# A change to a kernel

A Trainium2 kernel in raw Bass. Each change is traced through the code before it is run; then its result is given, and at the end why.

## The inputs

From the reference program:

~~~python
kernel_name = 'mk_gps_d1_gnn_r32_d39d21'
~~~

The reference program's inputs, by name, type and shape:

~~~text
x: float32 [3125, 256]
src: int32 [50000]
dst: int32 [50000]
edge_weight: float32 [50000]
L0_gnn_weight_l: float32 [256, 256]
L0_gnn_bias_l: float32 [256]
L0_gnn_weight_r: float32 [256, 256]
L0_gnn_bias_r: float32 [256]
L0_mix_wq: float32 [256, 256]
L0_mix_wk: float32 [256, 256]
L0_mix_wv: float32 [256, 256]
L0_mix_wo: float32 [256, 256]
L0_mix_bo: float32 [256]
L0_mix_ln_k_g: float32 [64]
L0_mix_ln_k_b: float32 [64]
L0_mix_ln_v_g: float32 [64]
L0_mix_ln_v_b: float32 [64]
L0_ffn_gate_w: float32 [256, 16]
L0_ffn_gate_b: float32 [16]
L0_ffn_w1: float32 [16, 256, 512]
L0_ffn_b1: float32 [16, 512]
L0_ffn_w2: float32 [16, 512, 256]
L0_ffn_b2: float32 [16, 256]
L0_ffn_gamma: float32 [256]
L0_ffn_beta: float32 [256]
~~~

## The kernel

This version passes the check below. Parts that the changes do not touch are left out, as marked.

~~~python
import itertools
from contextlib import ExitStack
import numpy as np
import concourse.bass as bass
from concourse import mybir
ALU = mybir.AluOpType
ACT = mybir.ActivationFunctionType
AX_X = mybir.AxisListType.X
F32 = mybir.dt.float32
I32 = mybir.dt.int32
U32 = mybir.dt.uint32
BF16 = mybir.dt.bfloat16
FP16 = mybir.dt.float16
P = 128
N = 3125
D = 256
DC = D // P
NT = -(-N // P)
TAIL = N - (NT - 1) * P
HEAD = 64
NE = 16
FF = 512
FC = FF // P
EPS = 1e-5
E = 50000
EP = 125
EC = E // EP
PARTS = (40, 60, 100, 100, 100)
PN = len(PARTS)
HB = 10
COL0 = [sum(PARTS[:k]) for k in range(PN)]
GROUPS = [-(-EP * n // (2 * P)) for n in PARTS]
PAIRS = [g + NT - 1 for g in GROUPS]
CODES = [4 * g for g in GROUPS]
# ... lines 35 to 37 left out
LAST_HALF = [2 - (EP * n <= (2 * g - 1) * P) for n, g in zip(PARTS, GROUPS)]
GT, JT = sum(GROUPS), sum(PAIRS)
NGM, NPM, CWM = max(GROUPS), max(PAIRS), max(CODES)
RING, RSP = 16, 8
BIAS16 = 8192.0
assert sum(PARTS) == EC and all(n % HB == 0 for n in PARTS) and HB % 2 == 0 and CWM <= 512 and NPM <= P
TB = 5
TI = NT // TB
MT = (2 * N + NE * (P - 1)) // P
MT += MT % 2
K_ID, K_IOTA, K_VAL = 0, P, P + 64
K_COL, K_TRASH, K_MAIN = K_VAL + NT, K_VAL + NT + 1, K_VAL + NT + 1 + MT
K_ONE, K_CEN, K_MSK, K_END = K_MAIN, K_MAIN + P, K_MAIN + 2 * P, K_MAIN + 3 * P
NMAX = max(PARTS)
H_TRI, H_ONE, H_ROW, H_END = 0, P, 2 * P, 2 * P + 512
K_CODE = K_END + H_END // 2 + NT * P // 2
def packed_table():
    h = np.zeros((P, H_END), np.float32)
    h[:, H_TRI:H_TRI + P] = np.arange(P)[:, None] < np.arange(P)[None, :]
    h[:, H_ONE:H_ONE + P] = 1
    h[:, H_ROW:H_ROW + 512] = np.repeat(np.arange(256), 2)
    top = (h.view(np.uint32) >> 16).astype(np.uint16)
    return np.ascontiguousarray(top).view(np.float32)
def constant_table():
# ... lines 62 to 72 left out
    c[:, K_COL:K_COL + 1] = p
    c[:, K_TRASH:K_TRASH + MT] = 2 * NT * P + p + P * np.arange(MT)
    slots = (p + P * np.arange(NT)[None, :])[:, :, None] + NT * P * np.arange(2)
    codes = np.ascontiguousarray((real[:, :, None] * (slots + int(BIAS16))).reshape(P, 2 * NT).astype(np.uint16)).view(np.float32)
# ... lines 77 to 79 left out
    def __init__(self, tensor, words, at=0):
        self.tensor, self.words, self.at = tensor, words, at
# ... lines 82 to 96 left out
def wait(eng, sem, value):
    if isinstance(value, int) and value <= 0:
        return
    eng.wait_ge(sem, value)
class Chain:
    def __init__(self, eng, sem):
        self.eng, self.sem, self.n, self.base = eng, sem, 0, 0
    def link(self, ins, apart=False):
        self.n += 1
        ins.then_inc(self.sem, 1)
        self.eng.wait_ge(self.sem, self.base + self.n)
        if apart:
            self.eng.nop(nofuse=True)
    def loop(self, start, end, per, body):
        first = self.n
        with self.eng.Fori(start, end) as i:
            self.base, self.n = (i - start) * per + first, 0
            body(i)
            assert self.n == per, (self.n, per)
        self.base, self.n = 0, first + (end - start) * per
    def rounds(self, n, per, body):
        body(0)
        self.loop(1, n, per, body)
def chunked(w):
    return w.rearrange("(c p) n -> p c n", p=P)
class Phase:
    def __init__(self, nc, ctx, tag):
        self.nc, self.ctx, self.tag, self.used = nc, ctx, tag, []
        ctx.callback(self.clear)
    def sb(self, name, shape, dt=F32):
        return self.ctx.enter_context(self.nc.sbuf_tensor(name, [P] + shape, dt))
    def sem(self, name):
        self.used.append(self.nc.alloc_semaphore(f"{self.tag}_{name}"))
        return self.used[-1]
    def clear(self):
        for used in self.used:
            self.nc.gpsimd.sem_clear(used)
            self.nc.release_semaphore(used)
    def sems(self, name, n):
        return [self.sem(f"{name}{k}") for k in range(n)]
LEAD = 6
LATE = 2
BACK = 8
SORT_STEPS = 16
KV_FIRST, KV_EVERY = J0[2] + 2, 6
FOLD = KV_FIRST + KV_EVERY * NT + 2
MIX_FIRST, MIX_EVERY = FOLD + 12, 2
W1_FIRST = FOLD - J0[PN - 1] + 14
assert MIX_FIRST + MIX_EVERY * (NT - 1) + 3 < JT
def halves(k, g):
    return range(LAST_HALF[k] if g == GROUPS[k] - 1 else 2)
LANDINGS = [list(itertools.accumulate(len(halves(k, g)) for k in range(PN) for g in range(GROUPS[k]) if (G0[k] + g) % RING == r))
            for r in range(RING)]
def work_pieces(k):
    return (3 * (PARTS[k + 1] // HB) + 3 if k + 1 < PN else 0) + (SORT_STEPS if k + 2 < PN else 0)
def tile_at(J, first, every):
    i, r = divmod(J - first, every)
    return i if r == 0 and 0 <= i < NT else None
def edge_stage(nc, m):
    with ExitStack() as ctx:
# ... lines 157 to 166 left out
        running, chosen_slot = a.cut([NT * NMAX]), a.cut([NT * NMAX])
        st6, mv, rstd, shift = a.cut([NT, 6]), a.cut([NT, 2]), a.cut([NT]), a.cut([NT])
        bucket, row_of, group_of = (a.cut([EC], BF16) for _ in range(3))
        code = a.cut([4 * EC], BF16)
# ... lines 171 to 188 left out
        before, total, ends, base, floor = (ph.sb(n, [NT]) for n in ("prefix", "bucket_total", "bucket_end", "slot_base", "end_group"))
# ... lines 190 to 194 left out
        hs = m.fetched[:, 3:3 + TB, :, :]
        names = ("consts packed numbers edges cleared wl_loaded w_loaded stats var_ready rooted norm_ready xn_ready xt_psum xt_ready h_psum "
                 "h_ready counted summed quad_ready quad_psum tabled shown placed closed table index_ready link act_link "
                 "arrived free paired added spread_made prepared prep_read kv_psum squared reduced kv_rooted kv_ready "
# ... lines 199 to 201 left out
        w_total = 16 * 15
        pair_tile = [m.bank[b][:, 0:D] for b in (0, 1, 7)]
        place_bank = m.bank[2:4]
        b_kv, b_acc, b_misc = m.bank[4], m.bank[5], m.bank[6]
        b_ks, b_vs = m.bank[5][:, D:D + P], m.bank[5][:, D + P:D + P + DC]
        b_mixed, b_weff, b_mix = m.bank[2], m.bank[3], (m.bank[4], m.bank[6])
        b_t, b_h = m.bank[0:2], m.bank[4:6]
        block = ctx.enter_context(nc.Block())
        @block.sync
        def _(sp):
# ... lines 212 to 223 left out
            for k in range(PN):
                for g in range(GROUPS[k]):
                    G = G0[k] + g
# ... lines 227 to 243 left out
        def _(pool):
            G = nc.gpsimd
# ... lines 246 to 263 left out
        def _(act):
            A = nc.scalar
# ... lines 266 to 280 left out
            def take_root(g):
                act.wait_ge(s["var_ready"], g + 1)
                A.activation(rstd[:, g * TB:(g + 1) * TB], mv[:, g * TB:(g + 1) * TB, 1], ACT.Sqrt,
                             bias=eps_x[:, :]).then_inc(s["rooted"], 1)
            def copy_t(t):
                act.wait_ge(s["xt_psum"], t + 1)
                A.copy(m.xnT[:, t, :], b_t[t % 2][:, 0:D]).then_inc(s["xt_ready"], 1)
            def copy_h(t):
                act.wait_ge(s["h_psum"], t + 1)
                wait(act, h_stored[t % TB], 16 * (t // TB))
                A.copy(hs[:, t % TB, 0, :], b_h[t % 2][:, 0:D]).then_inc(s["h_ready"], 1)
                A.activation(hs[:, t % TB, 1, :], b_h[t % 2][:, 0:D], ACT.Copy, scale=-1.0).then_inc(s["h_ready"], 1)
# ... lines 293 to 300 left out
            act.wait_ge(s["prepared"], 1)
            A.copy(wkv[:, 0, :], m.bank[4][:, :]).then_inc(s["prep_read"], 1)
            A.copy(wkv[:, 1, :], m.bank[5][:, :]).then_inc(s["prep_read"], 1)
            A.copy(woT[:, :, :], m.bank[7][:, :].rearrange("p (c d) -> p c d", c=DC)).then_inc(s["prep_read"], 1)
            place_of = [act.alloc_register(f"group{u}") for u in range(8)]
            bucket_of = [act.alloc_register(f"spread_bucket{u}") for u in range(8)]
# ... lines 307 to 327 left out
            def square(i):
                act.wait_ge(s["kv_psum"], i + 1)
                wait(act, s["reduced"], i)
                A.activation(squares[:, :], b_kv[:, :], ACT.Square).then_inc(s["squared"], 1)
            def kv_root(i):
                act.wait_ge(s["reduced"], i + 1)
                A.activation(root[:, :], ssum[:, :], ACT.Sqrt, bias=eps_kv[:, :]).then_inc(s["kv_rooted"], 1)
# ... lines 335 to 350 left out
        def _(dve):
            V = nc.vector
            c = Chain(dve, s["link"])
            buckets = [dve.alloc_register(f"bucket{u}") for u in range(8)]
            col = m.C[:, K_COL:K_COL + 1]
            def stats(g):
                dve.wait_ge(x_in[g], 32 if g == TI - 1 else 16)
                for t in range(g * TB, (g + 1) * TB):
                    V.bn_stats(st6[:, t, :], m.Y[:, t, :]).then_inc(s["stats"], 1)
                for t in range(g * TB, (g + 1) * TB):
                    dve.wait_ge(s["stats"], t + 1)
                    last = V.bn_aggr(mv[:, t, :], st6[:, t, :])
                last.then_inc(s["var_ready"], 1)
            def factors(g):
                at = slice(g * TB, (g + 1) * TB)
                dve.wait_ge(s["rooted"], g + 1)
                c.link(V.reciprocal(rstd[:, at], rstd[:, at]))
                V.scalar_tensor_tensor(shift[:, at], mv[:, at, 0], -1.0, rstd[:, at], ALU.mult, ALU.mult).then_inc(s["norm_ready"], 1)
            def edges_of(k):
                return slice(COL0[k], COL0[k] + PARTS[k])
            def hot_of(k):
                n = PARTS[k]
                return onehot[e, 0:NT * n].rearrange("p (b t) -> p b t", b=NT), running[e, 0:NT * n].rearrange("p (b t) -> p b t", b=NT)
# ... lines 374 to 387 left out
            def order_part(k):
                dve.wait_ge(s["summed"], k + 1)
                sums = [b_misc[:, at:at + NT * HB].rearrange("p (b t) -> p b t", b=NT) for at in (0, NT * HB)]
                V.tensor_reduce(before[:, :], sums[0], AX_X, ALU.add)
                c.link(V.tensor_reduce(total[:, :], sums[1], AX_X, ALU.add))
                c.link(V.tensor_tensor_scan(ends[:, :], total[:, :], total[:, :], 0.0, ALU.add, ALU.max))
                c.link(V.tensor_tensor(base[:, :], ends[:, :], total[:, :], ALU.subtract))
                c.link(V.tensor_copy(ends_i[:, :], ends[:, :]))
                c.link(V.scalar_tensor_tensor(base[:, :], base[:, :], 1.0, before[:, :], ALU.subtract, ALU.add))
# ... lines 397 to 413 left out
            def pair_numbers(k):
                c.link(V.tensor_scalar(ends_i[:, :], ends_i[:, :], 8, None, ALU.logical_shift_right))
                c.link(V.tensor_copy(floor[:, :], ends_i[:, :]))
                last = slice(0, NT - 1)
                c.link(V.tensor_scalar(over[:, last], floor[:, last], col, None, ALU.is_le))
                c.link(V.tensor_reduce(quad[:, 2:3], over[:, last], AX_X, ALU.add))
                c.link(V.scalar_tensor_tensor(quad[:, 2:3], quad[:, 2:3], float(J0[k] + 1), col, ALU.add, ALU.add))
                c.link(V.tensor_tensor(floor[:, :], floor[:, :], m.iota[:, 0:NT], ALU.add))
                c.link(V.tensor_scalar(over[:, last], floor[:, last], col, None, ALU.is_lt))
                c.link(V.tensor_reduce(quad[:, 0:1], over[:, last], AX_X, ALU.add))
                V.scalar_tensor_tensor(quad[:, 1:2], col, float(G0[k] + 1), quad[:, 0:1], ALU.add, ALU.subtract).then_inc(s["quad_ready"], 1)
            def keep_rows(k):
                dve.wait_ge(s["quad_psum"], k + 1)
                V.tensor_copy(rows[0:1, k, :, :], b_misc[0:1, 0:3 * P].rearrange("p (r j) -> p r j", r=3)).then_inc(s["tabled"], 1)
# ... lines 428 to 441 left out
            def in_pairs(v):
                return v.rearrange("p (q r) -> p q r", r=2)
# ... lines 444 to 485 left out
            def add(k, j):
                J = J0[k] + j
                if j % 8 == 0:
                    dve.wait_ge(s["tabled"], k + 1)
                    dve.load(buckets, rows[0:1, k, 0, j:j + 8])
                at = dve.snap(buckets[j % 8], min_val=0, max_val=NT - 1)
                dve.wait_ge(s["paired"], J + 1)
                wait(dve, s["added"], J)
                wait(dve, s["mix_added"], mixes)
                tile = m.Y[:, bass.ds(at, 1), :]
                V.tensor_tensor(tile, tile, pair_tile[J % 3].unsqueeze(1), ALU.add).then_inc(s["added"], 1)
            def add_mix(i, J):
                dve.wait_ge(s["mix_psum"], i + 1)
                dve.wait_ge(s["added"], J)
                V.tensor_tensor(m.Y[:, i, :], m.Y[:, i, :], b_mix[i % 2][:, 0:D], ALU.add).then_inc(s["mix_added"], 1)
            def reduce_kv(i):
                dve.wait_ge(s["squared"], i + 1)
                wait(dve, s["kv_rooted"], i)
                V.tensor_reduce(ssum[:, :], squares[:, :].rearrange("p (h d) -> p h d", d=HEAD), AX_X,
                                ALU.add).then_inc(s["reduced"], 1)
            def scale_kv(i):
                dve.wait_ge(s["kv_rooted"], i + 1)
                c.link(V.reciprocal(rs[:, :], root[:, :]))
                wait(dve, s["kv_used"], i)
                V.scalar_tensor_tensor(kv[:, :].rearrange("p (h d) -> p h d", d=HEAD),
                                       b_kv[:, :].rearrange("p (h d) -> p h d", d=HEAD), float(HEAD) ** 0.5,
                                       rs[:, :].unsqueeze(2).to_broadcast([P, 8, HEAD]),
                                       ALU.mult, ALU.mult).then_inc(s["kv_ready"], 1)
# ... lines 514 to 562 left out
            for _ in count_part(0):
                pass
            stats(0)
            order_part(0)
            factors(0)
            stats(1)
            slots = slots_of(0)
            for _ in range(5):
                next(slots)
            factors(1)
            for _ in slots:
                pass
            stats(2)
            dve.wait_ge(s["consts"], 16)
            encode(edges_of(0))
            factors(2)
            for q in range(PARTS[0] // HB):
                for _ in show(0, q):
                    pass
                if q + 3 < TI:
                    stats(q + 3)
                    factors(q + 3)
            pair_numbers(0)
# ... lines 586 to 596 left out
            for k in range(PN):
                work, pieces, done = window_work(k), work_pieces(k), 0
                steps = PAIRS[k] - 4 if k else pieces // 2
                for j in range(PAIRS[k]):
                    J = now = J0[k] + j
# ... lines 602 to 626 left out
        def _(pe):
            T = nc.tensor
            arrive = [pe.alloc_register(f"arrive{u}") for u in range(8)]
            def sum_counts(k):
                n = PARTS[k]
                pe.wait_ge(s["counted"], k + 1)
                hot = onehot[e, 0:NT * n].rearrange("p (b t) -> p b t", b=NT)
                for at, w in ((0, tri_h), (NT * HB, ones_h)):
                    for q in range(n // HB):
                        last = T.matmul(b_misc[:, at:at + NT * HB].rearrange("p (b t) -> p b t", b=NT), w[e, :],
                                        hot[:, :, q * HB:(q + 1) * HB], start=(q == 0), stop=(q == n // HB - 1))
                last.then_inc(s["summed"], 1)
            def turn_rows(k):
                pe.wait_ge(s["quad_ready"], k + 1)
                for r in range(3):
                    last = T.transpose(b_misc[0:1, r * P:(r + 1) * P], quad[:, r:r + 1], m.ident)
                last.then_inc(s["quad_psum"], 1)
            def open_places(k):
                wait(pe, s["table"], k)
                for h in range(2):
                    T.matmul(place_bank[h][:, 0:CODES[k]], zero_h[:, 0:P], zero_h[:, 0:CODES[k]], start=True, stop=False)
            def close_places(k):
                for h in range(2):
                    last = T.matmul(place_bank[h][:, 0:CODES[k]], zero_h[:, 0:P], zero_h[:, 0:CODES[k]], start=False, stop=True)
                last.then_inc(s["closed"], 1)
            def place(k, q, lo, hi):
                B = B0[k] + q
# ... lines 654 to 665 left out
            def turn(t):
                pe.wait_ge(s["xn_ready"], t + 1)
                wait(pe, s["xt_ready"], t - 1)
                for x in range(DC):
                    last = T.transpose(b_t[t % 2][:, x * P:(x + 1) * P], xn[:, t % 6, x * P:(x + 1) * P], m.ident)
                last.then_inc(s["xt_psum"], 1)
            def project(t):
                pe.wait_ge(s["xt_ready"], t + 1)
                wait(pe, s["h_ready"], 2 * (t - 1))
                for x in range(DC):
                    last = T.matmul(b_h[t % 2][:, 0:D], m.xnT[:, t, x * P:(x + 1) * P], wl[:, x, :],
                                    start=(x == 0), stop=(x == DC - 1))
                last.then_inc(s["h_psum"], 1)
# ... lines 679 to 695 left out
            for x in range(DC):
                for half, w in enumerate((wk_sb, wv_sb)):
                    for h in range(DC):
                        T.matmul(m.bank[4 + x][:, half * D + h * P:half * D + (h + 1) * P],
                                 w[:, h, x * P:(x + 1) * P], center, start=True, stop=True)
            for o in range(DC):
                for x in range(DC):
                    last = T.transpose(m.bank[7][:, x * D + o * P:x * D + (o + 1) * P],
                                       wo_sb[:, o, x * P:(x + 1) * P], m.ident)
            last.then_inc(s["prepared"], 1)
            turn_rows(1)
            def keys(i):
                if i == 0:
                    T.matmul(b_acc[:, :], zero_h[:, 0:P], zero_h[:, :], start=True, stop=False)
                wait(pe, s["kv_ready"], i)
                for x in range(DC):
                    last = T.matmul(b_kv[:, :], m.xnT[:, i, x * P:(x + 1) * P], wkv[:, x, :], start=(x == 0), stop=(x == DC - 1))
                last.then_inc(s["kv_psum"], 1)
# ... lines 714 to 728 left out
            def mix(i):
                wait(pe, s["mix_added"], i - 1)
                T.matmul(b_mix[i % 2][:, 0:D], ones[0:3, :], bias_rows[0:3, :], start=True, stop=False)
                for x in range(DC):
                    last = T.matmul(b_mix[i % 2][:, 0:D], m.xnT[:, i, x * P:(x + 1) * P], weff[:, x, :],
                                    start=False, stop=(x == DC - 1))
                last.then_inc(s["mix_psum"], 1)
            def add_pair(k, j):
                J = J0[k] + j
# ... lines 738 to 750 left out
            for k in range(PN):
                for j in range(PAIRS[k]):
                    J = J0[k] + j
                    if J == 2:
                        pe.wait_ge(s["prep_read"], 3)
                    add_pair(k, j)
                    for q in range(PARTS[k + 1] // HB) if k + 1 < PN else ():
                        if J == shown_at[k + 1, q] + 1:
                            place(k + 1, q, 0, HB // 2)
                        if J == shown_at[k + 1, q] + 2:
                            place(k + 1, q, HB // 2, HB)
                    if k + 2 < PN and J == counted_at[k + 2] + 1:
                        sum_counts(k + 2)
                    if k + 2 < PN and J == numbered_at[k + 2] + 1:
                        turn_rows(k + 2)
                    if (i := tile_at(J, KV_FIRST, KV_EVERY)) is not None:
                        keys(i)
                    if (i := tile_at(J, KV_FIRST + 5, KV_EVERY)) is not None:
                        accumulate(i)
                    if J == FOLD + 2:
                        pe.wait_ge(s["kv_folded"], 1)
                        for x in range(DC):
                            last = T.matmul(b_mixed[:, x * D:(x + 1) * D], kvT[:, x, :], woT[:, x, :], start=True, stop=True)
                        last.then_inc(s["mixed_psum"], 1)
                    if J == FOLD + 6:
                        pe.wait_ge(s["mixed_ready"], 1)
                        for o in range(DC):
                            for x in range(DC):
                                last = T.matmul(b_weff[:, o * D:(o + 1) * D], wq_sb[:, x, o * P:(o + 1) * P], mixed[:, x, :],
                                                start=(x == 0), stop=(x == DC - 1))
                        last.then_inc(s["weff_psum"], 1)
                    if (i := tile_at(J, MIX_FIRST, MIX_EVERY)) is not None:
                        if i == 0:
                            pe.wait_ge(s["weff_ready"], 1)
                        mix(i)
ZR = 4
BETA_FIRST = 8
LOADS_AHEAD = 12
SUMS = 6
W2_FIRST = 12
def moe_stage(nc, m):
    with ExitStack() as ctx:
        ph = Phase(nc, ctx, "moe")
        z_all = ph.sb("normed_nodes", [NT, D])
        staging, work = ph.sb("w1_now", [2 * DC * FF]), ph.sb("tile_work", [(2 * ZR + 6) * D])
        a = Arena(work, (2 * ZR + 6) * D)
        z, zT, hT, y = a.cut([ZR, D]), a.cut([2, D]), a.cut([2, FF]), a.cut([ZR, D])
        w1_now = staging[:, :].rearrange("p (a c f) -> p a c f", a=2, c=DC)
        gamma, beta = ph.sb("gamma", [D]), ph.sb("beta", [D])
        b1_cols, b2_now, expert_i = ph.sb("b1_columns", [NE * FC]), ph.sb("b2_now", [2, D]), ph.sb("tile_expert", [MT], I32)
        take_i, put_i = ph.sb("take_row", [MT], I32), ph.sb("put_row", [MT], I32)
        share, ex2 = ph.sb("share", [NT, 2]), ph.sb("exp_gap", [NT])
        st6, mv, eps, crt = ph.sb("rt_stats", [NT, 6]), ph.sb("rt_mean_var", [NT, 2]), ph.sb("rt_eps", [1]), ph.sb("cb_root", [NT])
        a = Arena(staging, 2 * DC * FF)
        tilehot = a.cut([NT * MT, 2], BF16).rearrange("p (t q) r -> p t q r", t=NT)
        gate, gate_b, b1_rows = a.cut([DC, NE]), a.cut([NE]), a.cut([P])
        a = Arena(work, (2 * ZR + 6) * D)
        chosen, zT2 = a.cut([NT * 2, NE]).rearrange("p (t r) e -> p t r e", r=2), a.cut([2, D])
        packed, token_code = a.cut([4 * P], BF16), a.cut([NT * 2], BF16)
        rstd, shift, root = a.cut([NT]), a.cut([NT]), a.cut([TB])
        logit, top, top_at, top_f = a.cut([TB, NE]), a.cut([TB, 8]), a.cut([TB, 8], U32), a.cut([TB, 2])
        both, seen, new = a.cut([TB, NE], BF16), a.cut([NE], BF16), a.cut([NE])
        rank, rank_i, rank_j, tile_f = a.cut([NT, 2]), a.cut([NT * 2], I32), a.cut([NT * 2], I32), a.cut([NT * 2])
        row_h, tile_h = a.cut([NT, 2], BF16), a.cut([NT, 2], BF16)
        n_i, tiles, tile_end, tile_start, over, ex_col = a.cut([NE], I32), a.cut([NE]), a.cut([NE]), a.cut([NE]), a.cut([NE]), a.cut([1])
        a = Arena(work, (2 * ZR + 6) * D, (ZR + 6) * D)
        bits, is_far = a.cut([MT], I32), a.cut([MT])
        a = Arena(m.W2, NE * FC * D, W2_FIRST * FC * D)
        rowcode = a.cut([NT * P, 2], BF16).rearrange("p (t q) r -> p t q r", t=NT)
        pick = a.cut([NT * 2, NE])
        tri_h, ones_h = packed[:, 0:P], packed[:, P:2 * P]
        iota2 = packed[:, 2 * P:4 * P].rearrange("p (q r) -> p q r", r=2)
        col = m.C[:, K_COL:K_COL + 1]
        a = Arena(m.W1, NE * DC * FF)
        diagonal, cy, co = a.cut([NT, 2 * P]), a.cut([4, D]), a.cut([4, D])
        got = Arena(m.W2, NE * FC * D).cut([NT, 2, D])
        names = ("params small w2_in eps_ready var_ready rooted link norm_ready z_ready z_stored zT_psum zT_read logit_psum logit_read "
                 "both_ready rank_psum seen_ready rowcode_ready b1_psum b1_ready counts expert_column expert_psum experts_ready "
                 "tilehot_ready slots_psum take_ready put_ready gap_ready gap_exp share_ready "
                 "tile_psum tile_ready w1_staged hT_psum hT_ready y_psum y_ready beta_added "
                 "diagonal_ready sum_psum cb_var cb_rooted centred result tail_out")
        s = {n: ph.sem(n) for n in names.split()}
        taken, put, b2_in = ph.sems("z_taken", ZR), ph.sems("y_put", ZR), ph.sems("b2_in", 2)
        landed, stored = ph.sems("sums_landed", NT), ph.sems("out_stored", 4)
        b_t, b_l, b_r, b_slot, b_b, b_n = m.bank[0:2], m.bank[2], m.bank[3], m.bank[5], m.bank[6], m.bank[7]
        b_zT, b_hT, b_y, b_sum = m.bank[0:2], m.bank[4:6], m.bank[6:8], m.bank[2:8]
        both_out = m.expert_out[0:2 * NT * P, :].rearrange("(r n) d -> n r d", r=2)
        block = ctx.enter_context(nc.Block())
        def batch(i):
            return slice(i * TB, (i + 1) * TB)
        def put_done(j):
            return put[j % ZR], 16 * (j // ZR + 1)
        @block.sync
        def _(sp):
            at = K_END + H_TRI // 2
            sp.dma_start(gate[:, :, :], m.gate_w.rearrange("(c p) e -> p c e", p=P)).then_inc(s["params"], 16)
            sp.dma_start(gate_b[:, :], m.gate_b.unsqueeze(0).to_broadcast([P, NE])).then_inc(s["params"], 16)
            sp.dma_start(packed[:, :].bitcast(F32), m.consts[:, at:at + 2 * P]).then_inc(s["params"], 16)
            sp.dma_start(b1_rows[0:NE * FC, :], m.b1.rearrange("e (c f) -> (e c) f", f=P)).then_inc(s["small"], 16)
            sp.dma_start(token_code[:, :].bitcast(F32), m.consts[:, K_CODE:K_CODE + NT]).then_inc(s["small"], 16)
            sp.dma_start(gamma[:, :], m.gamma.unsqueeze(0).to_broadcast([P, D])).then_inc(s["small"], 16)
            sp.dma_start(beta[:, :], m.beta.unsqueeze(0).to_broadcast([P, D])).then_inc(s["small"], 16)
            for e in range(NE):
                if e == W2_FIRST:
                    sp.wait_ge(s["slots_psum"], 1)
                sp.dma_start(m.w2_sb[:, e, :, :], m.w2[e].rearrange("(c p) d -> p c d", p=P)).then_inc(s["w2_in"], 16)
            sp.wait_ge(s["experts_ready"], 1)
            for j in range(MT):
                expert = sp.value_load(expert_i[0:1, j:j + 1], min_val=0, max_val=NE - 1)
                wait(sp, s["y_ready"], j - 1)
                sp.dma_start(b2_now[:, j % 2, :], m.b2[bass.ds(expert, 1), :].to_broadcast([P, D])).then_inc(b2_in[j % 2], 16)
            for r in range(ZR):
                sp.wait_ge(put[r], 16 * (MT // ZR))
            def load(t):
                n = TAIL if t == NT - 1 else P
                sp.dma_start(got[0:n, t, :, :], both_out[t * P:t * P + n, :, :]).then_inc(landed[t], 16)
            for t in range(LOADS_AHEAD):
                load(t)
            for t in range(NT):
                n = TAIL if t == NT - 1 else P
                sp.wait_ge(s["result"], t + 1)
                sp.dma_start(m.out[t * P:t * P + n, :], co[0:n, t % 4, :]).then_inc(stored[t % 4], 16)
                if t + LOADS_AHEAD < NT:
                    load(t + LOADS_AHEAD)
            for r in range(4):
                sp.wait_ge(stored[r], 16 * len(range(r, NT, 4)))
        @block.gpsimd
        def _(pool):
            G = nc.gpsimd
            for t in range(NT):
                pool.wait_ge(s["z_ready"], t + 1)
                pool.dma_start(m.z_rows[t * P:(t + 1) * P, :], z_all[:, t, :]).then_inc(s["z_stored"], 16)
            pool.wait_ge(s["z_stored"], 16 * NT)
            pool.wait_ge(s["take_ready"], 1)
            pool.nop(nofuse=True)
            def take(j):
                wait(pool, s["tile_psum"], j - ZR + 1)
                G.indirect_dma_start(z[:, j % ZR, :], None, m.z_rows,
                                     bass.IndirectOffsetOnAxis(ap=take_i[:, j:j + 1], axis=0)).then_inc(taken[j % ZR], 16)
            for j in range(ZR - 1):
                take(j)
            pool.wait_ge(s["put_ready"], 1)
            pool.nop(nofuse=True)
            for j in range(MT):
                if j + ZR - 1 < MT:
                    take(j + ZR - 1)
                pool.wait_ge(s["y_ready"], j + 1)
                G.indirect_dma_start(m.expert_out, bass.IndirectOffsetOnAxis(ap=put_i[:, j:j + 1], axis=0),
                                     y[:, j % ZR, :], None).then_inc(put[j % ZR], 16)
        @block.scalar
        def _(act):
            A = nc.scalar
            def take_root(i):
                act.wait_ge(s["var_ready"], i + 1)
                A.activation(root[:, :], mv[:, batch(i), 1], ACT.Sqrt, bias=eps[:, :]).then_inc(s["rooted"], 1)
            def copy_t(t):
                act.wait_ge(s["zT_psum"], t + 1)
                wait(act, s["logit_psum"], t - 1)
                A.copy(zT2[:, t % 2, :], b_t[t % 2][:, 0:D]).then_inc(s["zT_read"], 1)
            act.wait_ge(s["eps_ready"], 1)
            take_root(0)
            for i in range(TI):
                act.wait_ge(s["norm_ready"], i + 1)
                for k in range(TB):
                    t = i * TB + k
                    A.activation(z_all[:, t, :], m.Y[:, t, :], ACT.Identity, bias=shift[:, t:t + 1],
                                 scale=rstd[:, t:t + 1]).then_inc(s["z_ready"], 1)
                    if t:
                        copy_t(t - 1)
                    if k == 1 and i + 1 < TI:
                        take_root(i + 1)
            copy_t(NT - 1)
            act.wait_ge(s["b1_psum"], 1)
            A.copy(b1_cols[:, :], b_b[:, 0:NE * FC]).then_inc(s["b1_ready"], 1)
            experts = [act.alloc_register(f"act_expert{u}") for u in range(8)]
            def expert_of(j):
                return act.snap(experts[j % 8], min_val=0, max_val=NE - 1)
            def stage_w1(j):
                if j % 8 == 0:
                    act.load(experts, expert_i[0:1, j:j + 8])
                wait(act, s["hT_psum"], j - 1)
                A.copy(w1_now[:, j % 2:j % 2 + 1, :, :].rearrange("p a c f -> p a (c f)"),
                       m.w1_sb[:, bass.ds(expert_of(j), 1), :, :].rearrange("p a c f -> p a (c f)")).then_inc(s["w1_staged"], 1)
            early = [act.alloc_register(f"relu_expert{u}") for u in range(8)]
            def relu(j):
                if j % 8 == 0:
                    act.load(early, expert_i[0:1, j:j + 8])
                act.wait_ge(s["hT_psum"], j + 1)
                wait(act, s["y_psum"], j - 1)
                expert = act.snap(early[j % 8], min_val=0, max_val=NE - 1)
                for f in range(FC):
                    last = A.activation(hT[:, j % 2, f * P:(f + 1) * P], b_hT[j % 2][:, f * P:(f + 1) * P],
                                        ACT.Relu, bias=b1_cols[:, bass.ds(expert * FC + f, 1)])
                last.then_inc(s["hT_ready"], 1)
            act.wait_ge(s["experts_ready"], 1)
            act.wait_ge(s["slots_psum"], 1)
            stage_w1(0)
            stage_w1(1)
            act.wait_ge(s["gap_ready"], 1)
            A.activation(ex2[:, :], share[:, :, 1], ACT.Exp).then_inc(s["gap_exp"], 1)
            for j in range(MT):
                relu(j)
                if j + 2 < MT:
                    stage_w1(j + 2)
            def diagonals(t):
                for r in range(2):
                    last = A.activation(diagonal[:, t, r * P:(r + 1) * P], m.ident, ACT.Copy, scale=share[:, t, r:r + 1])
                last.then_inc(s["diagonal_ready"], 1)
            act.wait_ge(s["share_ready"], 1)
            act.wait_ge(s["w1_staged"], MT)
            for t in range(6):
                diagonals(t)
            for t in range(NT):
                if t + 6 < NT:
                    diagonals(t + 6)
                act.wait_ge(s["cb_var"], t + 1)
                A.activation(crt[:, t:t + 1], mv[:, t, 1:2], ACT.Sqrt, bias=eps[:, :]).then_inc(s["cb_rooted"], 1)
        @block.tensor
        def _(pe):
            T = nc.tensor
            def turn(t):
                pe.wait_ge(s["z_ready"], t + 1)
                wait(pe, s["zT_read"], t - 1)
                for c in range(DC):
                    last = T.transpose(b_t[t % 2][:, c * P:(c + 1) * P], z_all[:, t, c * P:(c + 1) * P], m.ident)
                last.then_inc(s["zT_psum"], 1)
            def logits(t):
                i, k = divmod(t, TB)
                pe.wait_ge(s["zT_read"], t + 1)
                if k == 0:
                    wait(pe, s["logit_read"], i)
                for c in range(DC):
                    last = T.matmul(b_l[:, k * NE:(k + 1) * NE], zT2[:, t % 2, c * P:(c + 1) * P], gate[:, c, :],
                                    start=(c == 0), stop=(c == DC - 1))
                last.then_inc(s["logit_psum"], 1)
            def rank_of(i):
                pe.wait_ge(s["both_ready"], i + 1)
                pe.wait_ge(s["seen_ready"], i + 1)
                T.matmul(b_r[:, 0:TB * NE], tri_h, both[:, :, :], start=True, stop=False)
                for k in range(TB - 1):
                    T.matmul(b_r[:, (k + 1) * NE:TB * NE], ones_h, both[:, k:k + 1, :].to_broadcast([P, TB - 1 - k, NE]),
                             start=False, stop=False)
                T.matmul(b_r[:, 0:TB * NE], ones_h, seen[:, :].unsqueeze(1).to_broadcast([P, TB, NE]), start=False,
                         stop=True).then_inc(s["rank_psum"], 1)
# ... lines 995 to 1009 left out
            pe.wait_ge(s["rowcode_ready"], TI)
            for t in range(NT):
                if t % TB == 0:
                    pe.wait_ge(s["tilehot_ready"], t // TB + 1)
                for r in range(2):
                    last = T.matmul(b_slot[:, 0:MT], rowcode[:, t, :, r], tilehot[:, t, :, r], start=(t == 0 and r == 0),
                                    stop=(t == NT - 1 and r == 1))
            last.then_inc(s["slots_psum"], 1)
            def enter(j):
                pe.wait_ge(taken[j % ZR], 16 * (j // ZR + 1))
                wait(pe, s["tile_ready"], j - 1)
                for c in range(DC):
                    last = T.transpose(b_zT[j % 2][:, c * P:(c + 1) * P], z[:, j % ZR, c * P:(c + 1) * P], m.ident)
                last.then_inc(s["tile_psum"], 1)
            def hidden(j):
                pe.wait_ge(s["tile_ready"], j + 1)
                pe.wait_ge(s["w1_staged"], j + 1)
                wait(pe, s["hT_ready"], j - 1)
                for f in range(FC):
                    for c in range(DC):
                        last = T.matmul(b_hT[j % 2][:, f * P:(f + 1) * P], w1_now[:, j % 2, c, f * P:(f + 1) * P],
                                        zT[:, j % 2, c * P:(c + 1) * P], start=(c == 0), stop=(c == DC - 1))
                last.then_inc(s["hT_psum"], 1)
            experts = [pe.alloc_register(f"pe_expert{u}") for u in range(8)]
            def output(j):
                if j % 8 == 0:
                    pe.load(experts, expert_i[0:1, j:j + 8])
                expert = pe.snap(experts[j % 8], min_val=0, max_val=NE - 1)
                pe.wait_ge(s["hT_ready"], j + 1)
                wait(pe, s["y_ready"], j - 1)
                for f in range(FC):
                    last = T.matmul(b_y[j % 2][:, 0:D], hT[:, j % 2, f * P:(f + 1) * P],
                                    m.w2_sb[:, bass.ds(expert, 1), f, :].rearrange("p a f -> p (a f)"),
                                    start=(f == 0), stop=(f == FC - 1))
                last.then_inc(s["y_psum"], 1)
            pe.wait_ge(s["experts_ready"], 1)
            pe.wait_ge(s["b1_ready"], 1)
            enter(0)
            enter(1)
            hidden(0)
            pe.wait_ge(s["w2_in"], 16 * NE)
            for j in range(MT):
                if j + 1 < MT:
                    hidden(j + 1)
                if j + 2 < MT:
                    enter(j + 2)
                output(j)
            def seed(t):
                wait(pe, s["centred"], t - SUMS + 1)
                T.matmul(b_sum[t % SUMS][:, 0:D], m.ident, z_all[:, t, :], start=True, stop=False)
            def add_up(t):
                n = TAIL if t == NT - 1 else P
                pe.wait_ge(s["diagonal_ready"], t + 1)
                pe.wait_ge(landed[t], 16)
                for r in range(2):
                    last = T.matmul(b_sum[t % SUMS][:, 0:D], diagonal[0:n, t, r * P:(r + 1) * P], got[0:n, t, r, :],
                                    start=False, stop=(r == 1))
                last.then_inc(s["sum_psum"], 1)
            pe.wait_ge(s["y_ready"], MT)
            seed(0)
            seed(1)
            for t in range(NT):
                if t + 2 < NT:
                    seed(t + 2)
                add_up(t)
        @block.vector
        def _(dve):
            V = nc.vector
            c = Chain(dve, s["link"])
            V.memset(seen[:, :], 0.0).then_inc(s["seen_ready"], 1)
            V.memset(eps[:, :], EPS).then_inc(s["eps_ready"], 1)
            def variances(i):
                for t in range(i * TB, (i + 1) * TB):
                    last = V.bn_stats(st6[:, t, :], m.Y[:, t, :])
                c.link(last)
                for t in range(i * TB, (i + 1) * TB):
                    last = V.bn_aggr(mv[:, t, :], st6[:, t, :])
                last.then_inc(s["var_ready"], 1)
            def factors(i):
                dve.wait_ge(s["rooted"], i + 1)
                c.link(V.reciprocal(rstd[:, batch(i)], root[:, :]))
                V.scalar_tensor_tensor(shift[:, batch(i)], mv[:, batch(i), 0], -1.0, rstd[:, batch(i)], ALU.mult,
                                       ALU.mult).then_inc(s["norm_ready"], 1)
            def choose(i):
# ... lines 1094 to 1127 left out
            def row_codes(i):
                shape = [P, TB, P, 2]
                codes = token_code[:, 2 * i * TB:2 * (i + 1) * TB].rearrange("p (t r) -> p t r", r=2)
                c.link(V.tensor_tensor(rowcode[:, batch(i), :, :], iota2[:, 0:P, :].unsqueeze(1).to_broadcast(shape),
                                       row_h[:, batch(i), :].unsqueeze(2).to_broadcast(shape), ALU.is_equal))
                V.tensor_tensor(rowcode[:, batch(i), :, :], rowcode[:, batch(i), :, :],
                                codes.unsqueeze(2).to_broadcast(shape), ALU.mult).then_inc(s["rowcode_ready"], 1)
# ... lines 1135 to 1148 left out
                place(i)
            dve.wait_ge(s["counts"], 1)
            c.link(V.tensor_scalar(n_i[:, :], b_n[:, 0:NE], float(P - 1), None, ALU.add))
            c.link(V.tensor_scalar(n_i[:, :], n_i[:, :], 7, None, ALU.logical_shift_right))
            c.link(V.tensor_copy(tiles[:, :], n_i[:, :]))
            c.link(V.tensor_tensor_scan(tile_end[:, :], tiles[:, :], tiles[:, :], 0.0, ALU.add, ALU.max))
            V.tensor_scalar(rank_j[:, :], rank_i[:, :], 7, None, ALU.logical_shift_right)
            V.tensor_scalar(over[:, :], tile_end[:, :], col, None, ALU.is_le)
            c.link(V.tensor_tensor(tile_start[:, :], tile_end[:, :], tiles[:, :], ALU.subtract))
            V.tensor_copy(tile_f[:, :], rank_j[:, :])
            c.link(V.tensor_reduce(ex_col[:, :], over[:, :], AX_X, ALU.add))
            V.tensor_scalar(ex_col[:, :], ex_col[:, :], float(NE - 1), None, ALU.min).then_inc(s["expert_column"], 1)
            c.link(V.tensor_tensor(pick[:, :, :], chosen[:, :, :, :].rearrange("p t r e -> p (t r) e"),
                                   tile_start[:, :].unsqueeze(1).to_broadcast([P, 2 * NT, NE]), ALU.mult))
            flat = rank[:, :, :].rearrange("p t r -> p (t r)")
            c.link(V.tensor_reduce(flat, pick[:, :, :], AX_X, ALU.add))
            c.link(V.tensor_tensor(tile_h[:, :, :].rearrange("p t r -> p (t r)"), flat, tile_f[:, :], ALU.add))
            for i in range(TI):
                shape = [P, TB, MT, 2]
                V.tensor_tensor(tilehot[:, batch(i), :, :], iota2[:, 0:MT, :].unsqueeze(1).to_broadcast(shape),
                                tile_h[:, batch(i), :].unsqueeze(2).to_broadcast(shape), ALU.is_equal).then_inc(s["tilehot_ready"], 1)
                if i == 0:
                    row_codes(TI - 1)
            dve.wait_ge(s["expert_psum"], 1)
            V.tensor_copy(expert_i[0:1, :], b_l[0:1, 0:MT]).then_inc(s["experts_ready"], 1)
            dve.wait_ge(s["slots_psum"], 1)
            c.link(V.tensor_scalar(bits[:, :], b_slot[:, 0:MT].bitcast(I32), 16, None, ALU.logical_shift_right))
            c.link(V.tensor_scalar(put_i[:, :], bits[:, :], BIAS16, BIAS16, ALU.max, ALU.subtract))
            c.link(V.tensor_scalar(is_far[:, :], put_i[:, :], float(NT * P), float(-NT * P), ALU.is_ge, ALU.mult))
            V.tensor_tensor(take_i[:, :], put_i[:, :], is_far[:, :], ALU.add).then_inc(s["take_ready"], 1)
            dve.wait_ge(s["take_ready"], 1)
            c.link(V.scalar_tensor_tensor(is_far[:, :], bits[:, :], BIAS16, m.C[:, K_TRASH:K_TRASH + MT], ALU.is_lt, ALU.mult))
            V.tensor_tensor(put_i[:, :], put_i[:, :], is_far[:, :], ALU.add).then_inc(s["put_ready"], 1)
            V.tensor_tensor(share[:, :, 1], share[:, :, 1], share[:, :, 0], ALU.subtract).then_inc(s["gap_ready"], 1)
            def enter(j):
                dve.wait_ge(s["tile_psum"], j + 1)
                wait(dve, s["hT_psum"], j - 1)
                V.tensor_copy(zT[:, j % 2, :], b_zT[j % 2][:, 0:D]).then_inc(s["tile_ready"], 1)
            enter(0)
            enter(1)
            dve.wait_ge(s["gap_exp"], 1)
            c.link(V.tensor_scalar(share[:, :, 0], ex2[:, :], 1.0, None, ALU.add))
            c.link(V.reciprocal(share[:, :, 0], share[:, :, 0]))
            V.tensor_tensor(share[:, :, 1], ex2[:, :], share[:, :, 0], ALU.mult).then_inc(s["share_ready"], 1)
            for j in range(MT):
                if j + 2 < MT:
                    enter(j + 2)
                t = j - BETA_FIRST
                if 0 <= t < NT:
                    V.tensor_tensor(m.Y[:, t, :], m.Y[:, t, :], beta[:, :], ALU.add).then_inc(s["beta_added"], 1)
                dve.wait_ge(s["y_psum"], j + 1)
                dve.wait_ge(b2_in[j % 2], 16 * (j // 2 + 1))
                if j >= ZR:
                    dve.wait_ge(*put_done(j - ZR))
                V.tensor_tensor(y[:, j % ZR, :], b_y[j % 2][:, 0:D], b2_now[:, j % 2, :], ALU.add).then_inc(s["y_ready"], 1)
            def stats(t):
                dve.wait_ge(s["sum_psum"], t + 1)
                c.link(V.bn_stats(st6[:, t, :], b_sum[t % SUMS][:, 0:D]))
                V.bn_aggr(mv[:, t, :], st6[:, t, :]).then_inc(s["cb_var"], 1)
            def finish(t):
                dve.wait_ge(s["cb_rooted"], t + 1)
                c.link(V.reciprocal(crt[:, t:t + 1], crt[:, t:t + 1]))
                wait(dve, s["result"], t - 3)
                V.scalar_tensor_tensor(cy[:, t % 4, :], b_sum[t % SUMS][:, 0:D], mv[:, t, 0:1], gamma[:, :], ALU.subtract,
                                       ALU.mult).then_inc(s["centred"], 1)
                dve.wait_ge(s["centred"], t + 1)
                if t >= 4:
                    dve.wait_ge(stored[t % 4], 16 * (t // 4))
                V.scalar_tensor_tensor(co[:, t % 4, :], cy[:, t % 4, :], crt[:, t:t + 1], m.Y[:, t, :],
                                       ALU.mult, ALU.add).then_inc(s["result"], 1)
            dve.wait_ge(s["beta_added"], NT)
            for t in range(NT):
                stats(t)
                if t >= 3:
                    finish(t - 3)
            for t in range(NT - 3, NT):
                finish(t)
class Memory:
    pass
def build(nc, x, src, dst, ew, wl, bl, wr, br, wq, wk, wv, wo, bo, kg, kb, vg, vb,
          gate_w, gate_b, w1, b1, w2, b2, gamma, beta, consts, out):
    m = Memory()
    m.x, m.src, m.dst, m.ew, m.consts, m.out = x, src, dst, ew, consts, out
    m.wl, m.bl, m.wr, m.br = wl, bl, wr, br
    m.wq, m.wk, m.wv, m.wo, m.bo = wq, wk, wv, wo, bo
    m.kg, m.kb, m.vg, m.vb = kg, kb, vg, vb
    m.gate_w, m.gate_b, m.w1, m.b1, m.w2, m.b2, m.gamma, m.beta = gate_w, gate_b, w1, b1, w2, b2, gamma, beta
    m.h_table = nc.dram_tensor("h_table", (2 * NT * P, D), F32, kind="Internal").ap()
    m.z_rows = nc.dram_tensor("z_rows", (NT * P, D), F32, kind="Internal").ap()
    m.expert_out = nc.dram_tensor("expert_out", ((2 * NT + MT) * P, D), F32, kind="Internal").ap()
    with ExitStack() as ctx:
        ph = Phase(nc, ctx, "whole")
        m.bank = [ctx.enter_context(nc.psum_tensor(f"bank{i}", [P, 512], F32)) for i in range(8)]
        m.C = ph.sb("constants", [K_MAIN])
        m.ident, m.iota = m.C[:, K_ID:K_ID + P], m.C[:, K_IOTA:K_IOTA + 64]
        m.Y = ph.sb("nodes", [NT, D])
        m.W1 = ph.sb("w1_all", [NE * DC * FF])
        m.W2 = ph.sb("w2_all", [NE * FC * D])
        m.w1_sb = m.W1[:, :].rearrange("p (e c f) -> p e c f", e=NE, c=DC)
        m.w2_sb = m.W2[:, :].rearrange("p (e c d) -> p e c d", e=NE, c=FC)
        a = Arena(m.W2, NE * FC * D)
        m.xnT, m.fetched = a.cut([NT, D]), a.cut([RING * 2 * D])
        m.fetched = m.fetched.rearrange("p (a h d) -> p a h d", a=RING, h=2)
        m.edge_words = a.at
        edge_stage(nc, m)
        moe_stage(nc, m)
_INS = ["x", "src", "dst", "edge_weight", "L0_gnn_weight_l", "L0_gnn_bias_l", "L0_gnn_weight_r", "L0_gnn_bias_r",
        "L0_mix_wq", "L0_mix_wk", "L0_mix_wv", "L0_mix_wo", "L0_mix_bo", "L0_mix_ln_k_g", "L0_mix_ln_k_b",
        "L0_mix_ln_v_g", "L0_mix_ln_v_b", "L0_ffn_gate_w", "L0_ffn_gate_b", "L0_ffn_w1", "L0_ffn_b1", "L0_ffn_w2",
        "L0_ffn_b2", "L0_ffn_gamma", "L0_ffn_beta"]
def kernel(**inputs):
    import concourse.bacc as _bacc
    from concourse.bass_utils import run_bass_kernel_spmd as _run
    nc = _bacc.Bacc("TRN2", target_bir_lowering=False, num_devices=1)
    arrays, args = {}, []
    feed = [(name, np.ascontiguousarray(inputs[name])) for name in _INS] + [("consts", constant_table())]
    for name, a in feed:
        arrays[f"in_{name}_dram"] = a
        args.append(nc.dram_tensor(f"in_{name}_dram", a.shape, mybir.dt.from_np(a.dtype), kind="ExternalInput").ap())
    args.append(nc.dram_tensor("out_0_dram", (N, D), F32, kind="ExternalOutput").ap())
# ... lines 1269 to 1272 left out
~~~

## The check

Each version is built for the chip and then run in the instruction-level simulator with its race detector on. The run must end, and the outputs must be finite and agree with the reference within bounds. A version can fail by a data race, a semaphore race, a deadlock, NaN or inf, wrong values, a read of memory that it has not written, or a refusal by the build. The simulator fills memory that was never written with NaN and refuses most reads of bytes that still belong to an earlier tile.

## Change 1, to the kernel above

~~~diff
--- before.py
+++ after.py
@@ -786,7 +786,8 @@
 ZR = 4
 BETA_FIRST = 8
 LOADS_AHEAD = 12
-SUMS = 6
+SUMS = 8
+AHEAD = 2
 W2_FIRST = 12
 def moe_stage(nc, m):
     with ExitStack() as ctx:
@@ -828,12 +829,12 @@
                  "both_ready rank_psum seen_ready rowcode_ready b1_psum b1_ready counts expert_column expert_psum experts_ready "
                  "tilehot_ready slots_psum take_ready put_ready gap_ready gap_exp share_ready "
                  "tile_psum tile_ready w1_staged hT_psum hT_ready y_psum y_ready beta_added "
-                 "diagonal_ready sum_psum cb_var cb_rooted centred result tail_out")
+                 "diagonal_ready sum_psum cb_stats cb_var cb_rstd cb_rooted centred result tail_out")
         s = {n: ph.sem(n) for n in names.split()}
         taken, put, b2_in = ph.sems("z_taken", ZR), ph.sems("y_put", ZR), ph.sems("b2_in", 2)
         landed, stored = ph.sems("sums_landed", NT), ph.sems("out_stored", 4)
         b_t, b_l, b_r, b_slot, b_b, b_n = m.bank[0:2], m.bank[2], m.bank[3], m.bank[5], m.bank[6], m.bank[7]
-        b_zT, b_hT, b_y, b_sum = m.bank[0:2], m.bank[4:6], m.bank[6:8], m.bank[2:8]
+        b_zT, b_hT, b_y, b_sum = m.bank[0:2], m.bank[4:6], m.bank[6:8], m.bank[2:8] + m.bank[0:2]
         both_out = m.expert_out[0:2 * NT * P, :].rearrange("(r n) d -> n r d", r=2)
         block = ctx.enter_context(nc.Block())
         def batch(i):
@@ -887,13 +888,13 @@
                 wait(pool, s["tile_psum"], j - ZR + 1)
                 G.indirect_dma_start(z[:, j % ZR, :], None, m.z_rows,
                                      bass.IndirectOffsetOnAxis(ap=take_i[:, j:j + 1], axis=0)).then_inc(taken[j % ZR], 16)
-            for j in range(ZR - 1):
+            for j in range(ZR):
                 take(j)
             pool.wait_ge(s["put_ready"], 1)
             pool.nop(nofuse=True)
             for j in range(MT):
-                if j + ZR - 1 < MT:
-                    take(j + ZR - 1)
+                if j + ZR < MT:
+                    take(j + ZR)
                 pool.wait_ge(s["y_ready"], j + 1)
                 G.indirect_dma_start(m.expert_out, bass.IndirectOffsetOnAxis(ap=put_i[:, j:j + 1], axis=0),
                                      y[:, j % ZR, :], None).then_inc(put[j % ZR], 16)
@@ -946,9 +947,11 @@
             act.wait_ge(s["slots_psum"], 1)
             stage_w1(0)
             stage_w1(1)
+            relu(0)
+            stage_w1(2)
             act.wait_ge(s["gap_ready"], 1)
             A.activation(ex2[:, :], share[:, :, 1], ACT.Exp).then_inc(s["gap_exp"], 1)
-            for j in range(MT):
+            for j in range(1, MT):
                 relu(j)
                 if j + 2 < MT:
                     stage_w1(j + 2)
@@ -1045,14 +1048,16 @@
             pe.wait_ge(s["experts_ready"], 1)
             pe.wait_ge(s["b1_ready"], 1)
             enter(0)
-            enter(1)
-            hidden(0)
-            pe.wait_ge(s["w2_in"], 16 * NE)
+            for j in range(AHEAD):
+                enter(j + 1)
+                hidden(j)
             for j in range(MT):
-                if j + 1 < MT:
-                    hidden(j + 1)
-                if j + 2 < MT:
-                    enter(j + 2)
+                if j + AHEAD < MT:
+                    hidden(j + AHEAD)
+                if j + AHEAD + 1 < MT:
+                    enter(j + AHEAD + 1)
+                if j == 0:
+                    pe.wait_ge(s["w2_in"], 16 * NE)
                 output(j)
             def seed(t):
                 wait(pe, s["centred"], t - SUMS + 1)
@@ -1184,15 +1189,15 @@
                 dve.wait_ge(s["tile_psum"], j + 1)
                 wait(dve, s["hT_psum"], j - 1)
                 V.tensor_copy(zT[:, j % 2, :], b_zT[j % 2][:, 0:D]).then_inc(s["tile_ready"], 1)
-            enter(0)
-            enter(1)
+            for j in range(AHEAD + 1):
+                enter(j)
             dve.wait_ge(s["gap_exp"], 1)
             c.link(V.tensor_scalar(share[:, :, 0], ex2[:, :], 1.0, None, ALU.add))
             c.link(V.reciprocal(share[:, :, 0], share[:, :, 0]))
             V.tensor_tensor(share[:, :, 1], ex2[:, :], share[:, :, 0], ALU.mult).then_inc(s["share_ready"], 1)
             for j in range(MT):
-                if j + 2 < MT:
-                    enter(j + 2)
+                if j + AHEAD + 1 < MT:
+                    enter(j + AHEAD + 1)
                 t = j - BETA_FIRST
                 if 0 <= t < NT:
                     V.tensor_tensor(m.Y[:, t, :], m.Y[:, t, :], beta[:, :], ALU.add).then_inc(s["beta_added"], 1)
@@ -1203,26 +1208,37 @@
                 V.tensor_tensor(y[:, j % ZR, :], b_y[j % 2][:, 0:D], b2_now[:, j % 2, :], ALU.add).then_inc(s["y_ready"], 1)
             def stats(t):
                 dve.wait_ge(s["sum_psum"], t + 1)
-                c.link(V.bn_stats(st6[:, t, :], b_sum[t % SUMS][:, 0:D]))
+                V.bn_stats(st6[:, t, :], b_sum[t % SUMS][:, 0:D]).then_inc(s["cb_stats"], 1)
+            def aggregate(t):
+                dve.wait_ge(s["cb_stats"], t + 1)
                 V.bn_aggr(mv[:, t, :], st6[:, t, :]).then_inc(s["cb_var"], 1)
-            def finish(t):
+            def invert(t):
                 dve.wait_ge(s["cb_rooted"], t + 1)
-                c.link(V.reciprocal(crt[:, t:t + 1], crt[:, t:t + 1]))
+                V.reciprocal(crt[:, t:t + 1], crt[:, t:t + 1]).then_inc(s["cb_rstd"], 1)
+            def centre(t):
+                dve.wait_ge(s["cb_var"], t + 1)
                 wait(dve, s["result"], t - 3)
                 V.scalar_tensor_tensor(cy[:, t % 4, :], b_sum[t % SUMS][:, 0:D], mv[:, t, 0:1], gamma[:, :], ALU.subtract,
                                        ALU.mult).then_inc(s["centred"], 1)
+            def finish(t):
                 dve.wait_ge(s["centred"], t + 1)
+                dve.wait_ge(s["cb_rstd"], t + 1)
                 if t >= 4:
                     dve.wait_ge(stored[t % 4], 16 * (t // 4))
                 V.scalar_tensor_tensor(co[:, t % 4, :], cy[:, t % 4, :], crt[:, t:t + 1], m.Y[:, t, :],
                                        ALU.mult, ALU.add).then_inc(s["result"], 1)
             dve.wait_ge(s["beta_added"], NT)
-            for t in range(NT):
-                stats(t)
+            for t in range(NT + 3):
+                if t < NT:
+                    stats(t)
+                if 1 <= t <= NT:
+                    centre(t - 1)
+                if t < NT:
+                    aggregate(t)
+                if 2 <= t <= NT + 1:
+                    invert(t - 2)
                 if t >= 3:
                     finish(t - 3)
-            for t in range(NT - 3, NT):
-                finish(t)
 class Memory:
     pass
 def build(nc, x, src, dst, ew, wl, bl, wr, br, wq, wk, wv, wo, bo, kg, kb, vg, vb,
~~~

### Trace

1. The diff, hunk by hunk.
- `SUMS` goes from 6 to 8 and `AHEAD = 2` is new.
- Semaphores `cb_stats` and `cb_rstd` are added. `b_sum` becomes banks 2..7, 0, 1.
- Pool issues `take(0..3)` before the `put_ready` wait, then `take(j + ZR)` in the loop (`z`, `taken`).
- ACT runs `relu(0)` and `stage_w1(2)` before the `gap_ready` wait (`hT`, `w1_now`).
- PE runs `hidden` two tiles ahead and `enter` three ahead. The `w2_in` wait moves to just before `output(0)`.
- DVE runs `enter(0..2)` before `gap_exp`, then `enter(j + 3)`.
- The combine is split into `stats`, `aggregate`, `invert`, `centre` and `finish`, over `range(NT + 3)`.

2. Sizes. MT = (6250 + 2032) // 128 = 64, which is even; NT = 25, D = 256. In `work`, `z` takes words 0..1024, `zT` 1024..1536, `hT` 1536..2560 and `y` 2560..3584. The overlay has `chosen` at 0..800, `zT2` at 800..1312 and `packed` at 1312..1568, with the small tiles running to about 2213. `bits` and `is_far` take 2560..2688.

3. Does `take(3)` land too early? It fills words 768..1024, over `chosen` and `zT2`, and no longer follows `put_ready`. It still follows `take_ready`. The last printed read of `chosen` is the `pick` product, linked before `take_ready`. PE reads `zT2` in `logits`, ahead of the slot matmuls on the same queue. The Trainium skill says matmuls complete in program order, and DVE waits for `slots_psum` before it forms `take_i`. `take_i` is not rewritten after `take_ready`, since the later DVE lines write `put_i`. This closes at `pool.wait_ge(s["take_ready"], 1)`.

4. Slot reuse in `z`. Iteration j issues `take(j+4)` with wait `tile_psum` >= j+1. Take 4 needs 1, so tile 0 has left slot 0. Take 34 needs 31. The last, take 63 at j = 59, needs 60, and tile 59 was its predecessor. Each `taken[r]` has one DMA in flight, because `tile_psum` j+1 follows PE's wait for that tile's 16. No two gathers share a count.

5. `relu(0)` ahead of the gap. It writes words 1536..2048, which cover `packed`, `rstd`, `both`, `rank` and others. Could a reader still be active? It waits `hT_psum` >= 1, which comes from `hidden(0)`. That waits `tile_ready` >= 1, which comes from DVE `enter(0)`, queued after the `gap_ready` instruction. The row-code and tile-hot readers also precede `slots_psum`. `b1_cols` is written by ACT itself, but PE waits `b1_ready` before `hidden(0)`, so its bytes have landed. `early` is loaded at j = 0, and `stage_w1(2)` uses `experts`, loaded by `stage_w1(0)`. Ordered.

6. Start-up, by hand, for a cycle.
- PE: `enter(0)`; `enter(1)`; `hidden(0)` needs `tile_ready` 1 and `w1_staged` 1; `enter(2)` needs `tile_ready` 1 and `taken[2]`; `hidden(1)` needs `tile_ready` 2 and `w1_staged` 2.
- DVE: `enter(2)` needs `tile_psum` 3 and `hT_psum` 1, both from PE work that precedes any need for tile 2.
- ACT: `stage_w1(0)` and `stage_w1(1)`, then `relu(0)` on `hT_psum` 1, `stage_w1(2)` on `hT_psum` 1, then Exp.
- `gap_ready` is issued by DVE before its `enter(0)`, so Exp runs and `gap_exp` frees DVE.
- PE j = 0: `hidden(2)` needs `tile_ready` 3, `w1_staged` 3 and `hT_ready` 1, all supplied above. `enter(3)` needs `tile_ready` 2 and `taken[3]`. No cycle at start.

7. Middle trip, PE j = 30. `hidden(32)` needs `tile_ready` 33, `w1_staged` 33 and `hT_ready` 31.
- DVE `enter(32)` is at its loop 29, after the addition for tile 28, which needs `y_psum` 29, from PE j = 28. It also needs `tile_psum` 33 (PE j = 29) and `hT_psum` 31.
- ACT supplies `relu(30)`, which needs `hT_psum` 31 and `y_psum` 29, and then `stage_w1(32)`.
- `enter(33)` needs `taken` from `take(33)` at Pool j = 29, after `y_ready` 29, the addition for tile 28.

Everything required is from earlier PE trips. DVE's `put_done(j - 4)` waits on a put whose preceding gather needs only tiles already transposed. Last trips: `hidden(63)` at j = 61, `enter(63)` at j = 60 on PE and DVE alike, and no surplus.

8. Do two slots still suffice with `hidden` two ahead?
- `hidden(32)` rewrites bank 4 after `hT_ready` >= 31, so `relu(30)` has read it.
- `stage_w1(32)` waits `hT_psum` 31, so `hidden(30)` has read that `w1_now` half.
- `relu(32)` waits `y_psum` 31, so `output(30)` has read that `hT` half.
- DVE `enter(32)` waits `hT_psum` 31, covering `zT`.
- PE `enter(33)` waits `tile_ready` 32, covering its bank.

Each two-slot buffer has its wait.

9. `hidden(1)` now runs before `w2_in`, and bank 5 was `b_slot`. DVE reads `b_slot` before `take_ready`, and `tile_ready` 2 follows that read, so no bank conflict arises. `hidden` reads only `w1_now` and `zT`; `output(0)`, the first `w2_sb` reader, still follows `pe.wait_ge(s["w2_in"], 16 * NE)`.

10. Banks 0 and 1 in `b_sum`. Seeds 6 and 7 need no `centred`. DVE's last reads of these banks raised `tile_ready` 64, which `hidden(63)` waited for. `seed(8)` writes bank 2 after `centred` >= 1; `seed(24)` waits 17, so tile 16 is centred. `stats` precedes `centre` on the strict FIFO of VectorE, and `finish` reads `cy`, not PSUM. If tile u is uncentred, PE can have seeded at most tile u+7, which is another bank. The Trainium skill's same-bank collision is therefore excluded. Each bank holds one group, opened by `start=True`.

11. The combine loop.
- Trip 0: `stats(0)`, `aggregate(0)` on `cb_stats` 1.
- Trip 1: `stats(1)`, `centre(0)` on `cb_var` 1, `aggregate(1)`.
- Trip 2: `stats(2)`, `centre(1)`, `aggregate(2)`, `invert(0)` on `cb_rooted` 1, which ACT gives after `cb_var` 1.
- Trip 3 adds `finish(0)`, needing `centred` 1 and `cb_rstd` 1.
- Trip 12: `centre(11)` needs `result` 8, from `finish(7)` at trip 10; it writes `cy` slot 3. `finish(9)` reads slot 1.
- Trips 25 to 27: `centre(24)`, `invert(23)`, `finish(22)`; `invert(24)`, `finish(23)`; `finish(24)`. All 25 results appear.

Would the removed links leave a stale same-engine read, which the Trainium skill warns of? `aggregate` waits `cb_stats`, `centre` waits `cb_var`, `finish` waits `centred` and `cb_rstd`, each the producer's own increment. The wait on `stored` before `co` is kept.

12. PE against DVE there: PE trip t seeds t+2 on `centred` >= t-5, from DVE trip t-5, whose `stats` needs only `sum_psum` t-4. ACT diagonals do not depend on DVE's trip. No cycle.

13. Semaphores in this stage come to 48 named plus 39 listed, 87, besides any held outside; the Trainium skill gives 256. The bodies of `choose` and `cut` are partly left out; nothing here turns on them beyond the word counts of step 2.

14. Weighing: every suspicion closed. The riskiest new access is the reuse of banks 0 and 1 as sum slots, closed by `wait(pe, s["centred"], t - SUMS + 1)` and the earlier `tile_ready` wait in `hidden(63)`. The forecast is a finished run with correct values.

Verdict before the run: it passes the check (chance of passing: 90 in 100).

### Result

The version passed the check. It also gave the right result on a Trainium2 chip.

## Why change 1 passed

A near version failed with a data race:

~~~text
RaceCondition: Single-core race (core 0)
READ(rt_mean_var) without proper synchronization with prior op WRITE(rt_mean_var) which is DVE instruction #1715, but this READ is only synchronized with DVE instructions through #1714.
Prior Instruction I-45437 : DVE BNStatsAggregate wait:S[moe_cb_stats]>=1 out=[dt.float32@rt_mean_var_set:[[50, 128], [1, 2]]] in=[dt.float32@rt_stats_set:[[150, 128], [1, 6]]]  update:S[moe_cb_var]++1
[cut]
~~~

From that version to this one:

~~~diff
--- before.py
+++ after.py
@@ -788,5 +788,5 @@
 LOADS_AHEAD = 12
 SUMS = 8
-AHEAD = 3
+AHEAD = 2
 W2_FIRST = 12
 def moe_stage(nc, m):
@@ -950,12 +950,10 @@
             relu(0)
             stage_w1(2)
-            relu(1)
-            stage_w1(3)
             act.wait_ge(s["gap_ready"], 1)
             A.activation(ex2[:, :], share[:, :, 1], ACT.Exp).then_inc(s["gap_exp"], 1)
-            for j in range(2, MT):
+            for j in range(1, MT):
+                relu(j)
                 if j + 2 < MT:
                     stage_w1(j + 2)
-                relu(j)
             def diagonals(t):
                 for r in range(2):
@@ -1054,5 +1052,4 @@
                 enter(j + 1)
                 hidden(j)
-            pe.wait_ge(s["w2_in"], 16 * NE)
             for j in range(MT):
                 if j + AHEAD < MT:
@@ -1060,4 +1057,6 @@
                 if j + AHEAD + 1 < MT:
                     enter(j + AHEAD + 1)
+                if j == 0:
+                    pe.wait_ge(s["w2_in"], 16 * NE)
                 output(j)
             def seed(t):
@@ -1218,4 +1217,5 @@
                 V.reciprocal(crt[:, t:t + 1], crt[:, t:t + 1]).then_inc(s["cb_rstd"], 1)
             def centre(t):
+                dve.wait_ge(s["cb_var"], t + 1)
                 wait(dve, s["result"], t - 3)
                 V.scalar_tensor_tensor(cy[:, t % 4, :], b_sum[t % SUMS][:, 0:D], mv[:, t, 0:1], gamma[:, :], ALU.subtract,
~~~

The change drops the serial link between statistics and use: `bn_stats`, `bn_aggr`, `reciprocal` and the two final products of a tile are now spread over several trips. The easiest break is `centre(t)`, whose operand `mv[:, t, 0:1]` was written by `aggregate(t)` on the same engine one trip earlier. Only `dve.wait_ge(s["cb_var"], t + 1)` orders that read.

The near version lacks this wait in `centre`. Its message names the earlier write as a `BNStatsAggregate` on `rt_mean_var`, DVE instruction #1715, waiting `moe_cb_stats` >= 1 and raising `moe_cb_var`. That is `aggregate(0)`. The read is synchronized only through #1714. The reader is not printed; it is likely `centre(0)`, since ACT's read waits on `cb_var` itself. The other differing hunks concern the expert loop and do not touch `mv`.

The deciding rule is a skill-page rule that the message agrees with: program order on VectorE does not make a same-engine read-after-write safe, and a `[P, 1]` scalar operand can be read stale. `stats(1)` stands between the two instructions, and the page reports that one intervening VectorE op removed the stale read it measured, yet the checker still demanded the semaphore. How the near version behaves on the chip: not run.

The expert loop holds by its own waits, such as `wait(act, s["hT_psum"], j - 1)`, and the sum banks by `wait(pe, s["centred"], t - SUMS + 1)`, except that seeds 0 to 7, the first sum in each bank, wait for nothing there; seeds 6 and 7, in banks 0 and 1, rest on the `tile_ready` wait of `hidden(63)`.

The trace in hindsight. The forecast was right. Step 11 decided it: it asked whether the removed links leave a stale same-engine read and closed that with "`centre` waits `cb_var`", the line the near version lacks. Step 14 ranked the reuse of banks 0 and 1 as riskiest instead.

Step 12 is false in "ACT diagonals do not depend on DVE's trip". `diagonals(t + 6)` is queued behind the previous trip's `act.wait_ge(s["cb_var"], t + 1)`; so `diagonals(7)` follows `cb_var` >= 1. No cycle results: through its diagonal `add_up(7)` then needs only `aggregate(0)`, which needs `sum_psum` 1.

The recounted sizes, waits and 87 semaphores agree. Steps 3 and 13 leaned on partly left-out `choose` and `cut`; the pass settles that doubt for the check, and the chip run gave the right result.

To carry over. When a VectorE chain is split so that producer and consumer fall in different trips, check that each consumer of a per-partition scalar has a wait or an explicit drain that covers its producer, even with another instruction between them.
